# A change to a kernel

A Trainium2 kernel in Tile for eight cores. Each change is traced through the code before it is run; then its result is given, and at the end why.

## The inputs

From the reference program:

~~~python
kernel_name = 'mk_perceiver_d1_seqx_r2_71a59c'
~~~

The reference program's inputs, by name, type and shape, before any split over the cores:

~~~text
x: bfloat16 [16, 64, 1024]
ctx_2048: bfloat16 [16, 1601, 1024]
L0_xattn_conv_w: bfloat16 [64, 64]
L0_xattn_conv_b: bfloat16 [64]
L0_xattn_bn_gamma: bfloat16 [64]
L0_xattn_bn_beta: bfloat16 [64]
L0_attn_Wq: bfloat16 [1024, 1024]
L0_attn_Wk: bfloat16 [1024, 1024]
L0_attn_Wv: bfloat16 [1024, 1024]
L0_attn_Wo: bfloat16 [1024, 1024]
L0_attn_lambda_q1: bfloat16 [64]
L0_attn_lambda_k1: bfloat16 [64]
L0_attn_lambda_q2: bfloat16 [64]
L0_attn_lambda_k2: bfloat16 [64]
L0_attn_g: bfloat16 [128]
L0_ffn_W1: bfloat16 [4096, 1024]
L0_ffn_b1: bfloat16 [4096]
L0_ffn_W2: bfloat16 [1024, 4096]
L0_ffn_b2: bfloat16 [1024]
~~~

## The kernel

This version passes the check below. Lines that stand in the diff are not repeated here, as marked.

~~~python
import math
from concourse import mybir
from concourse.bass import MemoryType
from concourse.masks import make_identity
BF = mybir.dt.bfloat16
F32 = mybir.dt.float32
I16 = mybir.dt.int16
ALU = mybir.AluOpType
AF = mybir.ActivationFunctionType
AX = mybir.AxisListType
ALL = ("core_a", "core_b", "hbm")
# ... lines 12 to 18 stand in the diff
        "x": (ALL, None, None),
        "ctx_2048": (ALL, None, None),
        "L0_ffn_W1": (ALL, None),
        "L0_ffn_b1": (ALL,),
        "L0_ffn_W2": (None, ALL),
    }
def kernel(tc, ins, outs):
    nc = tc.nc
    x = ins["x"].rearrange("b c n -> (b c) n")
# ... lines 28 to 33 stand in the diff
    psum = tc.alloc_tile_pool(name="psum", bufs=1, space=MemoryType.PSUM)
    def mm(name):
        return psum.tile([128, 512], F32, name=name, tag="mm", bufs=5)
    def tp(name):
        return psum.tile([128, 8, 128], BF, name=name, tag="tp", bufs=3)
    def P(shape, dt, name):
        return pers.tile(shape, dt, name=name)
    x_bf = P([128, 1024], BF, "x_bf")
    x1 = P([128, 1024], F32, "x1")
    x1b = P([128, 1024], BF, "x1b")
    x1T = P([128, 8, 128], BF, "x1T")
    xx1 = P([128, 1024], F32, "xx1")
    x1c = x1
    tt = x1
    x2 = P([128, 1024], F32, "x2")
    xnb = x1b
    wq = P([128, 8, 1024], BF, "wq")
    wk = P([128, 8, 1024], BF, "wk")
    wv = P([128, 8, 1024], BF, "wv")
    w1T = P([128, 8, 512], BF, "w1T")
    w2T = P([128, 4, 1024], BF, "w2T")
    idn = P([128, 128], BF, "idn")
# ... lines 56 to 69 stand in the diff
    b2 = P([128, 1024], BF, "b2")
    abd = P([128, 8, 128], BF, "abd")
    s_i = [0]
    def sc(n=1):
        a = s_i[0]
        s_i[0] += 1
        return P([128, n], F32, f"sc{a}")
    wpool = tc.alloc_tile_pool(name="wpool", bufs=1)
    ctxp = tc.alloc_tile_pool(name="ctxp", bufs=1)
    nc.sync.dma_start(out=x_bf[:], in_=x)
    cx = [ctxp.tile([128, 13, 1024], BF, name=f"cx{b}") for b in range(2)]
    wn = [wpool.tile([128, 4096], BF, name=f"wn{j}") for j in range(2)]
    def load_ctx(b, t0, t1):
        nc.sync.dma_start(out=cx[b][:, t0:t1, :], in_=ctx[b, t0 * 128:t1 * 128, :].rearrange("(t p) n -> p t n", p=128))
    for t0 in range(0, 12, 2):
        for b in range(2):
            load_ctx(b, t0, t0 + 2)
    for b in range(2):
        nc.sync.dma_start(out=cx[b][0:65, 12, :], in_=ctx[b, 1536:1601, :])
    for h in range(2):
        nc.sync.dma_start(out=wn[0][:, h * 2048:(h + 1) * 2048].rearrange("p (t n) -> p t n", t=2), in_=ins["L0_ffn_W1"][h * 256:(h + 1) * 256, :].rearrange("(t p) n -> p t n", p=128))
    for h in range(2):
        nc.sync.dma_start(out=wn[1][:, h * 2048:(h + 1) * 2048].rearrange("p (t n) -> p t n", t=4), in_=ins["L0_ffn_W2"][h * 512:(h + 1) * 512, :].rearrange("(t p) n -> p t n", p=128))
    def load_w(t, name):
# ... lines 94 to 108 stand in the diff
        for h in range(2):
# ... lines 110 to 195 stand in the diff
    ft = sc(4)
    V.tensor_tensor(out=ft[:], in0=f[:], in1=rsum[:], op=ALU.mult)
    V.tensor_reduce(out=tot[:], in_=ft[:], axis=AX.X, op=ALU.add)
    V.reciprocal(out=rt[:], in_=tot[:])
    wcs = P([128, 4, 130], BF, "wcs")
# ... lines 201 to 277 stand in the diff
        A.activation(out=tt[:, hs], in_=tt[:, hs], func=AF.Relu, bias=bbi[:], scale=bsc[:])
        V.tensor_tensor(out=x2[:, hs], in0=tt[:, hs], in1=xx1[:, hs], op=ALU.add)
# ... lines 280 to 422 stand in the diff
                    ph[ht] = mm("ph")
                for k in range(4):
# ... lines 425 to 459 stand in the diff
    V.reciprocal(out=inv[:], in_=scl[:])
    ob = late.tile([128, 1024], BF, name="ob", tag="onb")
    oall = [wv[:, 2 * q:2 * q + 2, :].rearrange("p a (c f) -> p (a c) f", f=256) for q in range(4)]
    ov = out.rearrange("(r p) n -> p r n", p=128)
    with tc.collective(replica_groups=GROUPS, shared_outs=oall, sems=4) as cc:
        for q in range(4):
            qs = slice(q * 256, q * 256 + 256)
            A.activation(out=yf[:, qs], in_=yf[:, qs], func=AF.Relu, scale=inv[:], bias=seven[:])
            V.tensor_scalar(out=yf[:, qs], in0=yf[:, qs], scalar1=14.0, scalar2=MAGIC - 7.0, op0=ALU.min, op1=ALU.add)
            V.tensor_scalar(out=yf[:, qs], in0=yf[:, qs], scalar1=MAGIC, scalar2=scl[:], op0=ALU.subtract, op1=ALU.mult)
            V.tensor_tensor(out=ob[:, qs], in0=yf[:, qs], in1=x3[:, qs], op=ALU.add)
            cc.remote_dma_broadcast_einops(oall[q], ob[:, qs], remote_sem=cc.sems[q], repeat="R p f -> S p R f")
        for q in range(4):
# ... lines 473 to 478 stand in the diff
    pers.release()
~~~

## The check

Each version is built for the chip and then run in the instruction-level simulator with its race detector on. The run must end, and the outputs must be finite and agree with the reference within bounds. A version can fail by a data race, a semaphore race, a deadlock, NaN or inf, wrong values, a read of memory that it has not written, or a refusal by the build. The simulator fills memory that was never written with NaN and refuses most reads of bytes that still belong to an earlier tile. Tile gives a tile its slot at its first write; tiles of one tag take their slots in the order in which the code first writes them, while other ready work may be reordered; a deadlock over slots is found when the kernel is built. The race detector takes semaphore waits and drains, with what follows from them, as order. Queue order serves between TensorE's matmuls and transposes, except in the row-tile case below; on another engine it does not order a compute instruction's write after an earlier compute instruction's read, whatever the distance. It also counts as data races, when nothing orders them, two engines on one PSUM bank and 32-partition quadrant, reads included; two matmuls from different row tiles of one tiling mode into one bank and quadrant; and two Pool instructions in which different Q7 cores both read or both write the same 16 partitions, the cores being counted from each operand's start partition. A wait on an engine's compute instruction covers its earlier compute instructions. Most reads of SBUF or PSUM bytes last written under another tensor's name are refused, padding included.

## Change 1, to the kernel above

~~~diff
--- before.py
+++ after.py
@@ -12,7 +12,7 @@
 GROUPS = [list(range(8))]
 LAMBDA_INIT = 0.8 - 0.6 * math.exp(-0.3 * 12)
 M = 1601
-CHUNKS = [(0, 512), (512, 512), (1024, 512), (1536, 65)]
+CHUNKS = [(0, 512), (512, 512), (1024, 384), (1408, 193)]
 MAGIC = 12582912.0
 def input_shard_spec():
     return {
@@ -28,6 +28,9 @@
     ctx = ins["ctx_2048"]
     out = outs[0].rearrange("b c n -> (b c) n")
     V, A, G, T = nc.vector, nc.scalar, nc.gpsimd, nc.tensor
+    EN = mybir.EngineType
+    order = tc.manual_schedule(engines={EN.PE, EN.DVE, EN.Activation, EN.SP})
+    order.__enter__()
     def ap3(t, k):
         return t[:].rearrange("p (a b) -> p a b", a=k)
     pers = tc.alloc_tile_pool(name="pers", bufs=1)
@@ -56,14 +59,13 @@
     idf = P([128, 128], F32, "idf")
     onesf = P([128, 128], F32, "onesf")
     comb = P([128, 128], F32, "comb")
-    mask = P([128, 64], F32, "mask")
-    mtmp = P([128, 64], F32, "mtmp")
+    maskb = P([128, 8, 64], BF, "maskb")
     nhalf = P([128, 8], F32, "nhalf")
     wc = P([128, 130], F32, "wc")
     wcn = P([128, 128], BF, "wcn")
-    cb = P([128, 1], F32, "cb")
-    gam = P([128, 1], F32, "gam")
-    bet = P([128, 1], F32, "bet")
+    smb = P([128, 4], BF, "smb")
+    smf = P([128, 4], F32, "smf")
+    cb, gam, bet = smf[:, 0:1], smf[:, 1:2], smf[:, 2:3]
     gat = P([128, 1], F32, "gat")
     lq = P([128, 4, 64], F32, "lq")
     b1 = P([128, 4], F32, "b1")
@@ -94,15 +96,20 @@
         for h in range(4):
             nc.sync.dma_start(out=t[:, 2 * h:2 * h + 2, :], in_=ins[name][h * 256:(h + 1) * 256, :].rearrange("(t p) n -> p t n", p=128))
     load_w(wq, "L0_attn_Wq")
-    load_w(wk, "L0_attn_Wk")
-    load_w(wv, "L0_attn_Wv")
+    nc.sync.dma_start(out=b2[:], in_=ins["L0_ffn_b2"][:].partition_broadcast(128))
+    bw = P([128, 4], F32, "bw")
     make_identity(nc, idn[:])
+    G.memset(nhalf[:], -0.5)
+    G.memset(bw[:], 0.0)
     G.memset(wcn[:], 0.0)
-    G.memset(nhalf[:], -0.5)
-    def rstd_of(var, eps):
-        ve, r = sc(), sc()
+    for h in range(2):
+        r = slice(64 * h, 64 * h + 64)
+        for i, n in enumerate(("L0_xattn_conv_b", "L0_xattn_bn_gamma", "L0_xattn_bn_beta")):
+            A.dma_start(out=smb[r, i:i + 1], in_=ins[n][:].unsqueeze(1))
+    def rstd_of(var, eps, n=1):
+        ve, r = sc(n), sc(n)
         V.tensor_scalar(out=ve[:], in0=var, scalar1=eps, scalar2=None, op0=ALU.add)
-        G.tensor_tensor(out=r[:], in0=ve[:], in1=nhalf[:, 0:1], op=ALU.pow)
+        G.tensor_tensor(out=r[:], in0=ve[:], in1=nhalf[:, 0:n], op=ALU.pow)
         return r
     def stats(src):
         st, mv = P([128, 12], F32, f"st{s_i[0]}"), sc(2)
@@ -110,86 +117,86 @@
             V.bn_stats(out=st[:, 6 * h:6 * h + 6], in_=src[:, 512 * h:512 * h + 512])
         V.bn_aggr(out=mv[:], in_=st[:])
         return mv
-    def transpose8(dst, src, scale=None):
-        pt = tp("ptx")
-        for k in range(8):
-            T.transpose(pt[:, k, :], src[:, k * 128:(k + 1) * 128], idn[:])
-        if scale is None:
-            V.tensor_copy(out=dst[:, 0:4, :], in_=pt[:, 0:4, :])
-            A.copy(out=dst[:, 4:8, :], in_=pt[:, 4:8, :])
-        else:
-            V.tensor_scalar(out=dst[:, 0:4, :], in0=pt[:, 0:4, :], scalar1=scale, scalar2=None, op0=ALU.mult)
-            A.mul(out=dst[:, 4:8, :], in_=pt[:, 4:8, :], mul=scale)
+    def norm_T(dst, nb, src, mv, rs):
+        nmr = sc()
+        V.scalar_tensor_tensor(out=nmr[:], in0=mv[:, 0:1], scalar=-1.0, in1=rs[:], op0=ALU.mult, op1=ALU.mult)
+        A.activation(out=nb[:, 512:1024], in_=src[:, 512:1024], func=AF.Identity, bias=nmr[:], scale=rs[:])
+        V.tensor_scalar(out=nb[:, 0:512], in0=src[:, 0:512], scalar1=mv[:, 0:1], scalar2=rs[:], op0=ALU.subtract, op1=ALU.mult)
+        for h in range(2):
+            pt = tp("ptx")
+            for k in range(4):
+                T.transpose(pt[:, k, :], nb[:, h * 512 + k * 128:h * 512 + (k + 1) * 128], idn[:])
+            (A.copy if h else V.tensor_copy)(out=dst[:, 4 * h:4 * h + 4, :], in_=pt[:, 0:4, :])
     mv = stats(x_bf)
     rs = rstd_of(mv[:, 1:2], 1e-5)
-    V.tensor_scalar(out=x1b[:], in0=x_bf[:], scalar1=mv[:, 0:1], scalar2=rs[:], op0=ALU.subtract, op1=ALU.mult)
-    transpose8(x1T, x1b)
-    V.tensor_scalar(out=x1[:], in0=x_bf[:], scalar1=mv[:, 0:1], scalar2=rs[:], op0=ALU.subtract, op1=ALU.mult)
+    norm_T(x1T, x1b, x_bf, mv, rs)
     for h in range(2):
         r = slice(64 * h, 64 * h + 64)
         G.dma_start(out=wcn[r, r], in_=ins["L0_xattn_conv_w"][:, :])
-    for t, n in ((cb, "L0_xattn_conv_b"), (gam, "L0_xattn_bn_gamma"), (bet, "L0_xattn_bn_beta")):
-        for h in range(2):
-            G.dma_start(out=t[64 * h:64 * h + 64, :], in_=ins[n][:].unsqueeze(1))
-    G.dma_start(out=gat[:], in_=ins["L0_attn_g"][:].unsqueeze(1))
     for i, n in enumerate(["q1", "k1", "q2", "k2"]):
         G.dma_start(out=lq[:, i, :], in_=ins["L0_attn_lambda_" + n][:].partition_broadcast(128))
     G.dma_start(out=b1[:], in_=ins["L0_ffn_b1"][:].rearrange("(t p) -> p t", p=128))
-    nc.sync.dma_start(out=b2[:], in_=ins["L0_ffn_b2"][:].partition_broadcast(128))
-    G.memset(onesf[:], 1.0)
-    G.memset(abd[:], 0.0)
-    V.tensor_copy(out=idf[:], in_=idn[:])
-    V.tensor_tensor(out=comb[:, 0:64], in0=idf[:, 0:64], in1=idf[:, 64:128], op=ALU.add)
-    V.tensor_scalar(out=comb[:, 64:128], in0=comb[:, 0:64], scalar1=1.0 / 16, scalar2=None, op0=ALU.mult)
-    V.tensor_copy(out=comb[:, 0:64], in_=comb[:, 64:128])
-    G.memset(mask[:], 0.0)
-    G.memset(mtmp[:], 0.0)
-    G.affine_select(out=mask[:], in_=mask[:], compare_op=ALU.is_ge, fill=-1e30, base=0, pattern=[[-1, 64]], channel_multiplier=1)
-    G.affine_select(out=mtmp[:], in_=mtmp[:], compare_op=ALU.is_ge, fill=-1e30, base=-64, pattern=[[-1, 64]], channel_multiplier=1)
-    V.tensor_copy(out=mask[64:128, :], in_=mtmp[64:128, :])
+    G.dma_start(out=gat[:], in_=ins["L0_attn_g"][:].unsqueeze(1))
     E = ctxp.tile([128, M], BF, name="E")
     nmx = P([128, 4], F32, "nmx")
     rsum = P([128, 4], F32, "rsum")
-    ev = 0
-    for ci, (m0, w) in enumerate(CHUNKS):
-        cT = [wpool.tile([128, 8, 512], BF, name=f"cT{b}", bufs=2) for b in range(2)]
-        nt = (w + 127) // 128
-        for i in range(nt):
-            mt = m0 // 128 + i
-            ms = min(128, M - mt * 128)
-            for b in range(2):
-                pt = tp("ptc")
-                for k in range(8):
-                    T.transpose(pt[:, k, 0:ms], cx[b][0:ms, mt, k * 128:(k + 1) * 128], idn[0:ms, 0:ms])
-                dst = cT[b][:, :, i * 128:i * 128 + ms]
-                if ev % 5 in (1, 3):
-                    A.copy(out=dst, in_=pt[:, :, 0:ms])
-                else:
-                    V.tensor_copy(out=dst, in_=pt[:, :, 0:ms])
-                ev += 1
+    CH = [0, 0, 0, 0, 1, 1, 1, 1, 2, 2, 2, 3, 3]
+    cT = {}
+    def energies(ci):
+        m0, w = CHUNKS[ci]
         en = mm("en")
         for k in range(8):
             for b in range(2):
-                T.matmul(en[b * 64:b * 64 + 64, 0:w], lhsT=x1T[:, k, b * 64:b * 64 + 64], rhs=cT[b][:, k, 0:w], start=k == 0, stop=k == 7)
+                T.matmul(en[b * 64:b * 64 + 64, 0:w], lhsT=x1T[:, k, b * 64:b * 64 + 64], rhs=cT[ci, b][:, k, 0:w], start=k == 0, stop=k == 7)
         V.tensor_reduce(out=nmx[:, ci:ci + 1], in_=en[:, 0:w], axis=AX.X, op=ALU.max, negate=True)
         A.activation(out=E[:, m0:m0 + w], in_=en[:, 0:w], func=AF.Exp, bias=nmx[:, ci:ci + 1], accum_out=rsum[:, ci:ci + 1])
-    pw = tp("pw")
-    T.transpose(pw[:, 0, :], wcn[:], idn[:])
-    V.tensor_copy(out=wc[:, 0:128], in_=pw[:, 0, :])
-    G.memset(wc[:, 128:130], 0.0)
-    G.memset(wc[0:64, 128:129], 1.0)
-    G.memset(wc[64:128, 129:130], 1.0)
-    G.tensor_tensor(out=xx1[:], in0=x_bf[:], in1=x1[:], op=ALU.add)
-    G.tensor_scalar(out=x1c[:], in0=x1[:], scalar1=cb[:], scalar2=None, op0=ALU.subtract)
-    lp = P([128, 2, 64], F32, "lp")
-    V.tensor_tensor(out=lp[:], in0=lq[:, 0:4:2, :], in1=lq[:, 1:4:2, :], op=ALU.mult)
-    ls, le, lam = sc(2), sc(2), sc()
-    V.tensor_reduce(out=ls[:], in_=lp[:], axis=AX.X, op=ALU.add)
-    A.activation(out=le[:], in_=ls[:], func=AF.Exp)
-    V.tensor_tensor(out=lam[:], in0=le[:, 0:1], in1=le[:, 1:2], op=ALU.subtract)
-    V.tensor_scalar(out=lam[:], in0=lam[:], scalar1=LAMBDA_INIT, scalar2=None, op0=ALU.add)
-    gsc = sc()
-    V.tensor_scalar(out=gsc[:], in0=gat[:], scalar1=1.0 - LAMBDA_INIT, scalar2=None, op0=ALU.mult)
+    def background(s):
+        if s == 2:
+            V.tensor_scalar(out=x1[:], in0=x_bf[:], scalar1=mv[:, 0:1], scalar2=rs[:], op0=ALU.subtract, op1=ALU.mult)
+            G.tensor_tensor(out=xx1[:], in0=x_bf[:], in1=x1[:], op=ALU.add)
+            G.memset(maskb[:], 0.0)
+            G.affine_select(out=maskb[0:64], in_=maskb[0:64], compare_op=ALU.is_ge, fill=-1e30, base=0, pattern=[[0, 8], [-1, 64]], channel_multiplier=1)
+            G.affine_select(out=maskb[64:128], in_=maskb[64:128], compare_op=ALU.is_ge, fill=-1e30, base=0, pattern=[[0, 8], [-1, 64]], channel_multiplier=1)
+            G.memset(onesf[:], 1.0)
+            G.memset(abd[:], 0.0)
+            G.memset(wc[:, 128:130], 0.0)
+            G.memset(wc[0:64, 128:129], 1.0)
+            G.memset(wc[64:128, 129:130], 1.0)
+        if s == 6:
+            V.tensor_copy(out=idf[:], in_=idn[:])
+            V.tensor_tensor(out=comb[:, 0:64], in0=idf[:, 0:64], in1=idf[:, 64:128], op=ALU.add)
+            V.tensor_scalar(out=comb[:, 64:128], in0=comb[:, 0:64], scalar1=1.0 / 16, scalar2=None, op0=ALU.mult)
+            V.tensor_copy(out=comb[:, 0:64], in_=comb[:, 64:128])
+        if s == 10:
+            V.tensor_copy(out=smf[:, 0:3], in_=smb[:, 0:3])
+            G.tensor_scalar(out=x1c[:], in0=x1[:], scalar1=cb, scalar2=None, op0=ALU.subtract)
+        if s == 14:
+            pw = tp("pw")
+            T.transpose(pw[:, 0, :], wcn[:], idn[:])
+            V.tensor_copy(out=wc[:, 0:128], in_=pw[:, 0, :])
+    steps = [(mt, b) for t0 in range(0, 13, 2) for b in range(2) for mt in range(t0, min(t0 + 2, 13))]
+    due = {}
+    for s, (mt, b) in enumerate(steps):
+        ci = CH[mt]
+        m0 = CHUNKS[ci][0]
+        if (ci, b) not in cT:
+            cT[ci, b] = wpool.tile([128, 8, 512], BF, name=f"cT{b}", bufs=2)
+        ms = min(128, M - mt * 128)
+        pt = tp("ptc")
+        for k in range(8):
+            T.transpose(pt[:, k, 0:ms], cx[b][0:ms, mt, k * 128:(k + 1) * 128], idn[0:ms, 0:ms])
+        dst = cT[ci, b][:, :, mt * 128 - m0:mt * 128 - m0 + ms]
+        if s % 5 in (1, 3):
+            A.copy(out=dst, in_=pt[:, :, 0:ms])
+        else:
+            V.tensor_copy(out=dst, in_=pt[:, :, 0:ms])
+        background(s)
+        if all(st in steps[:s + 1] for st in steps if CH[st[0]] == ci):
+            due[s + 2] = ci
+        if s in due:
+            energies(due.pop(s))
+    for ci in due.values():
+        energies(ci)
     nm, f, tot, rt = sc(), sc(4), sc(), sc()
     V.tensor_reduce(out=nm[:], in_=nmx[:], axis=AX.X, op=ALU.min)
     A.activation(out=f[:], in_=nmx[:], func=AF.Exp, bias=nm[:], scale=-1.0)
@@ -201,77 +208,96 @@
     for ci in range(4):
         V.tensor_scalar(out=wcs[:, ci, :], in0=wc[:], scalar1=f[:, ci:ci + 1], scalar2=rt[:], op0=ALU.mult, op1=ALU.mult)
     aT = ctxp.tile([128, 13, 2, 64], BF, name="aT")
-    for g0 in range(0, 13, 3):
+    def attnT(g0):
         n = min(3, 13 - g0)
         pa = mm("pa")
         ms = 128 if g0 < 12 else 65
         for i in range(n):
             mt = g0 + i
-            T.matmul(pa[0:ms, i * 130:i * 130 + 130], lhsT=E[:, mt * 128:mt * 128 + ms], rhs=wcs[:, mt // 4, :], start=True, stop=True)
+            T.matmul(pa[0:ms, i * 130:i * 130 + 130], lhsT=E[:, mt * 128:mt * 128 + ms], rhs=wcs[:, CH[mt], :], start=True, stop=True)
         pav = pa[0:ms, 0:n * 130].rearrange("p (i c) -> p i c", c=130)
         den = P([128, 3, 2], F32, f"den{g0}")
         V.tensor_scalar(out=den[0:ms, 0:n, :], in0=pav[:, :, 128:130], scalar1=1e-9, scalar2=None, op0=ALU.add)
         V.reciprocal(out=den[0:ms, 0:n, :], in_=den[0:ms, 0:n, :])
         V.tensor_tensor(out=aT[0:ms, g0:g0 + n, :, :], in0=pav[:, :, 0:128].rearrange("p i (b c) -> p i b c", b=2),
                         in1=den[0:ms, 0:n, :].unsqueeze(3).to_broadcast([ms, n, 2, 64]), op=ALU.mult)
+    def xr_mm(xr, c0, w, mts):
+        for mt in mts:
+            ms = 128 if mt < 12 else 65
+            for b in range(2):
+                T.matmul(xr[b * 64:b * 64 + 64, 0:w], lhsT=aT[0:ms, mt, b, :], rhs=cx[b][0:ms, mt, c0:c0 + w], start=mt == 0, stop=mt == 12)
+    bst = P([128, 18], F32, "bst")
+    def t_stats(i, xr, c0, w):
+        V.tensor_tensor(out=tt[:, c0:c0 + w], in0=x1c[:, c0:c0 + w], in1=xr[:, 0:w], op=ALU.subtract)
+        V.bn_stats(out=bst[:, 6 * i:6 * i + 6], in_=tt[:, c0:c0 + w])
+    xr0 = mm("xr")
+    for g0 in range(0, 13, 3):
+        attnT(g0)
+        if g0 >= 3:
+            xr_mm(xr0, 0, 512, range(g0 - 3, g0))
+    xr_mm(xr0, 0, 512, [12])
+    xr1, xr2 = mm("xr"), mm("xr")
+    xr_mm(xr1, 512, 256, range(13))
+    xr_mm(xr2, 768, 256, range(13))
+    a1 = wpool.tile([128, 4096], BF, name="a1", tag="cT0", bufs=2)
+    for q in range(2):
+        A.activation(out=a1[:, q * 2048:q * 2048 + 2048], in_=wn[0][:, q * 2048:q * 2048 + 2048], func=AF.Abs)
+    t_stats(0, xr0, 0, 512)
+    V.tensor_tensor(out=a1[:, 0:1024], in0=a1[:, 0:1024], in1=a1[:, 1024:2048], op=ALU.max)
+    V.tensor_tensor(out=a1[:, 2048:3072], in0=a1[:, 2048:3072], in1=a1[:, 3072:4096], op=ALU.max)
+    t_stats(1, xr1, 512, 256)
+    V.tensor_tensor(out=a1[:, 0:1024], in0=a1[:, 0:1024], in1=a1[:, 2048:3072], op=ALU.max)
+    V.tensor_tensor(out=a1[:, 0:512], in0=a1[:, 0:512], in1=a1[:, 512:1024], op=ALU.max)
+    V.tensor_tensor(out=a1[:, 0:256], in0=a1[:, 0:256], in1=a1[:, 256:512], op=ALU.max)
+    V.tensor_reduce(out=bw[:, 2:3], in_=a1[:, 0:256], axis=AX.X, op=ALU.max)
+    t_stats(2, xr2, 768, 256)
+    bsv = bst[:].rearrange("p (a b) -> p a b", b=3)
+    ctxp.release()
+    late = tc.alloc_tile_pool(name="late", bufs=1)
+    wo = late.tile([128, 8, 1024], BF, name="wo")
+    x3 = late.tile([128, 1024], F32, name="x3")
+    V.bn_aggr(out=bw[:, 0:2], in_=bst[:])
+    V.scalar_tensor_tensor(out=bw[:, 1:2], in0=bw[:, 0:1], scalar=bw[:, 0:1], in1=bw[:, 1:2], op0=ALU.mult, op1=ALU.add)
     def allgather(dst, src):
         with tc.collective(replica_groups=GROUPS, shared_outs=[dst], sems=1) as cc:
             (recv,) = cc.sems
             cc.remote_dma_broadcast_einops(dst, src, remote_sem=recv, repeat="R p f -> S p R f")
             cc.wait_inc(recv, 16, acquire=[dst])
-    wmx = sc(2)
-    for j in range(2):
-        a1 = wpool.tile([128, 4096], BF, name="a1", tag="cT0", bufs=2)
-        for q in range(2):
-            qs = slice(q * 2048, q * 2048 + 2048)
-            V.tensor_scalar(out=a1[:, qs].bitcast(I16), in0=wn[j][:, qs].bitcast(I16), scalar1=0x7FFF, scalar2=None, op0=ALU.bitwise_and)
-            V.tensor_tensor(out=a1[:, q * 2048:q * 2048 + 1024], in0=a1[:, q * 2048:q * 2048 + 1024], in1=a1[:, q * 2048 + 1024:q * 2048 + 2048], op=ALU.max)
-        V.tensor_tensor(out=a1[:, 0:1024], in0=a1[:, 0:1024], in1=a1[:, 2048:3072], op=ALU.max)
-        V.tensor_tensor(out=a1[:, 0:512], in0=a1[:, 0:512], in1=a1[:, 512:1024], op=ALU.max)
-        V.tensor_reduce(out=wmx[:, j:j + 1], in_=a1[:, 0:512], axis=AX.X, op=ALU.max)
-    wall = P([128, 8, 2], F32, "wall")
-    allgather(wall[:], wmx[:])
-    def allmax(src, name):
+    ball = P([128, 8, 4], F32, "ball")
+    allgather(ball[:], bw[:])
+    G.tensor_copy(out=wk[0:1, 0, 0:4], in_=ball[0:1, 0, 0:4])
+    load_w(wk, "L0_attn_Wk")
+    load_w(wv, "L0_attn_Wv")
+    load_w(wo, "L0_attn_Wo")
+    def allmax(src):
         pm = mm("pm")
         T.transpose(pm[:, 0:128], src.to_broadcast([128, 128]), idf[:])
         r = sc()
         V.tensor_reduce(out=r[:], in_=pm[:, 0:128], axis=AX.X, op=ALU.max)
         return r
+    def warm(n):
+        pd = mm("warm")
+        for i in range(n):
+            T.matmul(pd[:], lhsT=idn[:], rhs=wq[:, 0, 0:512], start=True, stop=True)
+    warm(8)
+    pb = mm("pb")
+    T.matmul(pb[:, 0:32], lhsT=comb[:], rhs=ball[:].rearrange("p r f -> p (r f)"), start=True, stop=True)
     wgm = sc(2)
-    V.tensor_reduce(out=wgm[:], in_=wall[:].rearrange("p r f -> p f r"), axis=AX.X, op=ALU.max)
-    dl, ndl = sc(2), sc(2)
-    for j in range(2):
-        r = allmax(wgm[:, j:j + 1], f"wm{j}")
-        V.tensor_scalar(out=dl[:, j:j + 1], in0=r[:], scalar1=0.05, scalar2=None, op0=ALU.mult)
-    V.tensor_scalar(out=ndl[:], in0=dl[:], scalar1=-1.0, scalar2=None, op0=ALU.mult)
-    bst = P([128, 12], F32, "bst")
-    for h in range(2):
-        xr = mm("xr")
-        for mt in range(13):
-            ms = 128 if mt < 12 else 65
-            for b in range(2):
-                T.matmul(xr[b * 64:b * 64 + 64, :], lhsT=aT[0:ms, mt, b, :], rhs=cx[b][0:ms, mt, h * 512:h * 512 + 512], start=mt == 0, stop=mt == 12)
-        V.tensor_tensor(out=tt[:, h * 512:h * 512 + 512], in0=x1c[:, h * 512:h * 512 + 512], in1=xr[:], op=ALU.subtract)
-        V.bn_stats(out=bst[:, 6 * h:6 * h + 6], in_=tt[:, h * 512:h * 512 + 512])
-    ctxp.release()
-    late = tc.alloc_tile_pool(name="late", bufs=1)
-    wo = late.tile([128, 8, 1024], BF, name="wo")
-    x3 = late.tile([128, 1024], F32, name="x3")
-    load_w(wo, "L0_attn_Wo")
-    bmv = sc(2)
-    V.bn_aggr(out=bmv[:], in_=bst[:])
-    V.scalar_tensor_tensor(out=bmv[:, 1:2], in0=bmv[:, 0:1], scalar=bmv[:, 0:1], in1=bmv[:, 1:2], op0=ALU.mult, op1=ALU.add)
-    ball = P([128, 8, 2], F32, "ball")
-    allgather(ball[:], bmv[:])
-    pb = mm("pb")
-    T.matmul(pb[:, 0:16], lhsT=comb[:], rhs=ball[:].rearrange("p r f -> p (r f)"), start=True, stop=True)
+    V.tensor_reduce(out=wgm[:, 0:1], in_=ball[:, :, 2], axis=AX.X, op=ALU.max)
     bm = sc(2)
-    V.tensor_reduce(out=bm[:], in_=pb[:, 0:16].rearrange("p (r f) -> p f r", f=2), axis=AX.X, op=ALU.add)
+    V.tensor_reduce(out=bm[:], in_=pb[:, 0:32].rearrange("p (r f) -> p f r", f=4)[:, 0:2, :], axis=AX.X, op=ALU.add)
     bvar, bsc, bbi = sc(), sc(), sc()
     V.scalar_tensor_tensor(out=bvar[:], in0=bm[:, 0:1], scalar=bm[:, 0:1], in1=bm[:, 1:2], op0=ALU.mult, op1=ALU.subtract, reverse1=True)
     brs = rstd_of(bvar[:], 1e-5)
-    V.tensor_tensor(out=bsc[:], in0=brs[:], in1=gam[:], op=ALU.mult)
-    V.scalar_tensor_tensor(out=bbi[:], in0=bm[:, 0:1], scalar=bsc[:], in1=bet[:], op0=ALU.mult, op1=ALU.subtract, reverse1=True)
+    dl, ndl = sc(2), sc(2)
+    def delta(j):
+        r = allmax(wgm[:, j:j + 1])
+        V.tensor_scalar(out=dl[:, j:j + 1], in0=r[:], scalar1=0.05, scalar2=None, op0=ALU.mult)
+        V.tensor_scalar(out=ndl[:, j:j + 1], in0=r[:], scalar1=-0.05, scalar2=None, op0=ALU.mult)
+    delta(0)
+    V.tensor_tensor(out=bsc[:], in0=brs[:], in1=gam, op=ALU.mult)
+    V.scalar_tensor_tensor(out=bbi[:], in0=bm[:, 0:1], scalar=bsc[:], in1=bet, op0=ALU.mult, op1=ALU.subtract, reverse1=True)
+    warm(12)
     st2, mv2 = P([128, 12], F32, "st2"), sc(2)
     for h in range(2):
         hs = slice(h * 512, h * 512 + 512)
@@ -280,143 +306,204 @@
         V.bn_stats(out=st2[:, 6 * h:6 * h + 6], in_=x2[:, hs])
     V.bn_aggr(out=mv2[:], in_=st2[:])
     rs2 = rstd_of(mv2[:, 1:2], 1e-5)
-    V.tensor_scalar(out=xnb[:], in0=x2[:], scalar1=mv2[:, 0:1], scalar2=rs2[:], op0=ALU.subtract, op1=ALU.mult)
     xnT = x1T
-    transpose8(xnT, xnb)
+    norm_T(xnT, xnb, x2, mv2, rs2)
+    lp = P([128, 2, 64], F32, "lp")
+    V.tensor_tensor(out=lp[:], in0=lq[:, 0:4:2, :], in1=lq[:, 1:4:2, :], op=ALU.mult)
+    ls, le, lam = sc(2), sc(2), sc()
+    V.tensor_reduce(out=ls[:], in_=lp[:], axis=AX.X, op=ALU.add)
+    A.activation(out=le[:], in_=ls[:], func=AF.Exp)
+    V.tensor_tensor(out=lam[:], in0=le[:, 0:1], in1=le[:, 1:2], op=ALU.subtract)
+    V.tensor_scalar(out=lam[:], in0=lam[:], scalar1=LAMBDA_INIT, scalar2=None, op0=ALU.add)
+    gsc = sc()
+    V.tensor_scalar(out=gsc[:], in0=gat[:], scalar1=1.0 - LAMBDA_INIT, scalar2=None, op0=ALU.mult)
+    tn, gq = {}, {}
+    def ternary(j, q):
+        if q == 0:
+            gq[j] = wpool.tile([128, 4096], BF, name="g1", tag="cT0", bufs=2)
+            tn[j] = wpool.tile([128, 4096], BF, name=f"tn{j}", tag="cT1", bufs=2)
+        qs = slice(q * 1024, q * 1024 + 1024)
+        V.tensor_scalar(out=gq[j][:, qs], in0=wn[j][:, qs], scalar1=dl[:, j:j + 1], scalar2=None, op0=ALU.is_gt)
+        V.tensor_scalar(out=tn[j][:, qs], in0=wn[j][:, qs], scalar1=ndl[:, j:j + 1], scalar2=None, op0=ALU.is_lt)
+        V.tensor_tensor(out=tn[j][:, qs], in0=gq[j][:, qs], in1=tn[j][:, qs], op=ALU.subtract)
+    def w_transpose(j, ht, copy):
+        pt = tp("ptw")
+        for k in range(8):
+            c0 = ht * 1024 + k * 128 if j == 0 else k * 512 + ht * 128
+            T.transpose(pt[:, k, :], tn[j][:, c0:c0 + 128], idn[:])
+        if j == 0:
+            copy(out=w1T[:, :, ht * 128:ht * 128 + 128], in_=pt[:])
+        else:
+            copy(out=w2T[:, ht, :].rearrange("p (d q) -> p d q", d=8), in_=pt[:])
+    dg = [sc(2), sc(2)]
+    pd = {}
+    def traces(j, i0, i1):
+        for q, lhs in ((0, wn[j]), (1, tn[j])):
+            if i0 == 0:
+                pd[j, q] = mm("pd")
+            for i in range(i0, i1):
+                bs = slice(i * 128, i * 128 + 128)
+                T.matmul(pd[j, q][:, 0:128], lhsT=lhs[:, bs], rhs=tn[j][:, bs], start=i == 0, stop=i == 31)
+    def traces_end(j):
+        for q in range(2):
+            junk = pers.tile([128, 128], F32, name=f"junk{j}{q}", tag="junk")
+            V.tensor_tensor(out=junk[:], in0=pd[j, q][:, 0:128], in1=idf[:], op=ALU.mult)
+            V.tensor_reduce(out=dg[j][:, q:q + 1], in_=junk[:], axis=AX.X, op=ALU.add)
+    alpha = sc(2)
+    def alpha_exchange(j):
+        dall = P([128, 8, 2], F32, f"dall{j}")
+        allgather(dall[:], dg[j][:])
+        return dall
+    def alpha_end(j, dall):
+        dr, ds, nn = sc(2), sc(2), sc()
+        V.tensor_reduce(out=dr[:], in_=dall[:].rearrange("p r f -> p f r"), axis=AX.X, op=ALU.add)
+        pa2 = mm("pa2")
+        T.matmul(pa2[:, 0:2], lhsT=onesf[:], rhs=dr[:], start=True, stop=True)
+        V.tensor_copy(out=ds[:], in_=pa2[:, 0:2])
+        V.tensor_scalar(out=nn[:], in0=ds[:, 1:2], scalar1=1.0, scalar2=None, op0=ALU.max)
+        V.reciprocal(out=nn[:], in_=nn[:])
+        V.tensor_tensor(out=alpha[:, j:j + 1], in0=ds[:, 0:1], in1=nn[:], op=ALU.mult)
     qT = x_bf[:].rearrange("p (k t) -> p k t", k=8)
     kT = P([128, 8, 128], BF, "kT")
-    for w, dst in ((wq, qT), (wk, kT)):
-        for g in range(2):
-            pq = mm("pq")
-            for j in range(4):
-                for k in range(8):
-                    T.matmul(pq[:, j * 128:j * 128 + 128], lhsT=w[:, k, (4 * g + j) * 128:(4 * g + j + 1) * 128], rhs=xnT[:, k, :], start=k == 0, stop=k == 7)
-            (V.tensor_copy if g else A.copy)(out=dst[:, 4 * g:4 * g + 4, :], in_=pq[:].rearrange("p (j t) -> p j t", j=4))
-    ex = []
-    rr = []
-    for c in range(2):
+    def proj(w, dst, g, copy):
+        pq = mm("pq")
+        for j in range(4):
+            for k in range(8):
+                T.matmul(pq[:, j * 128:j * 128 + 128], lhsT=w[:, k, (4 * g + j) * 128:(4 * g + j + 1) * 128], rhs=xnT[:, k, :], start=k == 0, stop=k == 7)
+        copy(out=dst[:, 4 * g:4 * g + 4, :], in_=pq[:].rearrange("p (j t) -> p j t", j=4))
+    def scores(g):
         sps = mm("sps")
-        for h in range(8):
+        T.matmul(sps[:], lhsT=idn[:], rhs=maskb[:].rearrange("p h s -> p (h s)"), start=True, stop=False)
+        for h in range(4):
             for b in range(2):
-                T.matmul(sps[b * 64:b * 64 + 64, h * 64:h * 64 + 64], lhsT=qT[c * 64:c * 64 + 64, h, b * 64:b * 64 + 64],
-                         rhs=kT[c * 64:c * 64 + 64, h, b * 64:b * 64 + 64], start=True, stop=True)
-        s3 = late.tile([128, 8, 64], F32, name=f"s3{c}", tag="s3")
-        e3 = late.tile([128, 8, 64], F32, name=f"e3{c}")
+                for c in range(2):
+                    T.matmul(sps[b * 64:b * 64 + 64, (c * 4 + h) * 64:(c * 4 + h) * 64 + 64], lhsT=qT[c * 64:c * 64 + 64, 4 * g + h, b * 64:b * 64 + 64],
+                             rhs=kT[c * 64:c * 64 + 64, 4 * g + h, b * 64:b * 64 + 64], start=False, stop=False)
+        T.matmul(sps[:], lhsT=idn[:], rhs=maskb[:].rearrange("p h s -> p (h s)"), start=False, stop=True)
+        return sps[:].rearrange("p (h s) -> p h s", h=8)
+    def softmax(g, sps):
+        s3 = late.tile([128, 8, 64], F32, name=f"s3{g}")
         mx, sm, r = sc(8), sc(8), sc(8)
-        V.tensor_tensor(out=s3[:], in0=sps[:].rearrange("p (h s) -> p h s", h=8), in1=mask[:].unsqueeze(1).to_broadcast([128, 8, 64]), op=ALU.add)
-        V.tensor_reduce(out=mx[:], in_=s3[:], axis=AX.X, op=ALU.max)
-        V.tensor_tensor(out=s3[:], in0=s3[:], in1=mx[:].unsqueeze(2).to_broadcast([128, 8, 64]), op=ALU.subtract)
-        A.activation(out=e3[:], in_=s3[:], func=AF.Exp, scale=0.125)
-        V.tensor_reduce(out=sm[:], in_=e3[:], axis=AX.X, op=ALU.add)
+        V.tensor_reduce(out=mx[:], in_=sps, axis=AX.X, op=ALU.max)
+        V.tensor_tensor(out=s3[:], in0=sps, in1=mx[:].unsqueeze(2).to_broadcast([128, 8, 64]), op=ALU.subtract)
+        A.activation(out=s3[:], in_=s3[:], func=AF.Exp, scale=0.125)
+        yield
+        V.tensor_reduce(out=sm[:], in_=s3[:], axis=AX.X, op=ALU.add)
         V.reciprocal(out=r[:], in_=sm[:])
-        if c == 1:
-            V.tensor_scalar(out=r[:], in0=r[:], scalar1=lam[:], scalar2=None, op0=ALU.mult)
-        V.tensor_tensor(out=e3[:], in0=e3[:], in1=r[:].unsqueeze(2).to_broadcast([128, 8, 64]), op=ALU.mult)
-        ex.append(e3)
-    for b in range(2):
-        r = slice(b * 64, b * 64 + 64)
-        V.tensor_tensor(out=abd[r, :, r], in0=ex[0][r, :, :], in1=ex[1][r, :, :], op=ALU.subtract)
-    dmy = sc()
-    A.activation(out=dmy[:], in_=nhalf[:, 0:1], func=AF.Sqrt, scale=-1.0)
+        V.tensor_scalar(out=r[:, 4:8], in0=r[:, 4:8], scalar1=lam[:], scalar2=None, op0=ALU.mult)
+        V.tensor_tensor(out=s3[:], in0=s3[:], in1=r[:].unsqueeze(2).to_broadcast([128, 8, 64]), op=ALU.mult)
+        for b in range(2):
+            rr = slice(b * 64, b * 64 + 64)
+            V.tensor_tensor(out=abd[rr, 4 * g:4 * g + 4, rr], in0=s3[rr, 0:4, :], in1=s3[rr, 4:8, :], op=ALU.subtract)
+        yield
     vv = late.tile([128, 1024], BF, name="vv")
-    for h in range(2):
+    def vproj(h):
         pv = mm("pv")
         for k in range(8):
             T.matmul(pv[:], lhsT=xnT[:, k, :], rhs=wv[:, k, h * 512:h * 512 + 512], start=k == 0, stop=k == 7)
-        (V.tensor_copy if h else A.copy)(out=vv[:, h * 512:h * 512 + 512], in_=pv[:])
+        A.copy(out=vv[:, h * 512:h * 512 + 512], in_=pv[:])
     atT = late.tile([128, 8, 128], BF, name="atT")
-    pt = tp("pta")
-    for h in range(8):
-        T.transpose(pt[:, h, :], abd[:, h, :], idn[:])
-    V.tensor_copy(out=atT[:, 0:4, :], in_=pt[:, 0:4, :])
-    A.copy(out=atT[:, 4:8, :], in_=pt[:, 4:8, :])
+    onb = late.tile([128, 1024], BF, name="onb", tag="onb")
+    oT = late.tile([128, 8, 128], BF, name="oT", tag="oT")
     osq = late.tile([128, 8, 128], F32, name="osq", tag="osq")
-    onb = late.tile([128, 1024], BF, name="onb", tag="onb")
-    ss, sq, rq = sc(8), sc(8), sc(8)
-    po = []
-    for g in range(2):
+    def av(g):
+        pt = tp("pta")
+        for h in range(4):
+            T.transpose(pt[:, h, :], abd[:, 4 * g + h, :], idn[:])
+        V.tensor_copy(out=atT[:, 4 * g:4 * g + 4, :], in_=pt[:, 0:4, :])
         p = mm("po")
         for j in range(4):
             h = 4 * g + j
             T.matmul(p[:, j * 128:j * 128 + 128], lhsT=atT[:, h, :], rhs=vv[:, h * 128:h * 128 + 128], start=True, stop=True)
-        A.activation(out=osq[:, 4 * g:4 * g + 4, :], in_=p[:].rearrange("p (j e) -> p j e", j=4), func=AF.Square)
-        V.tensor_reduce(out=ss[:, 4 * g:4 * g + 4], in_=osq[:, 4 * g:4 * g + 4, :], axis=AX.X, op=ALU.add)
-        po.append(p)
-    V.tensor_scalar(out=sq[:], in0=ss[:], scalar1=1.0 / 128, scalar2=1e-5, op0=ALU.mult, op1=ALU.add)
-    A.activation(out=sq[:], in_=sq[:], func=AF.Sqrt)
-    V.reciprocal(out=rq[:], in_=sq[:])
-    for g in range(2):
-        V.tensor_tensor(out=onb[:, g * 512:g * 512 + 512].rearrange("p (j e) -> p j e", j=4), in0=po[g][:].rearrange("p (j e) -> p j e", j=4),
-                        in1=rq[:, 4 * g:4 * g + 4].unsqueeze(2).to_broadcast([128, 4, 128]), op=ALU.mult)
-    oT = late.tile([128, 8, 128], BF, name="oT", tag="oT")
-    transpose8(oT, onb, scale=gsc[:])
+        p3 = p[:].rearrange("p (j e) -> p j e", j=4)
+        ss, ve, rq = sc(4), sc(4), sc(4)
+        A.activation(out=osq[:, 4 * g:4 * g + 4, :], in_=p3, func=AF.Square)
+        yield
+        V.tensor_reduce(out=ss[:], in_=osq[:, 4 * g:4 * g + 4, :], axis=AX.X, op=ALU.add)
+        V.tensor_scalar(out=ve[:], in0=ss[:], scalar1=1.0 / 128, scalar2=1e-5, op0=ALU.mult, op1=ALU.add)
+        G.tensor_tensor(out=rq[:], in0=ve[:], in1=nhalf[:, 0:4], op=ALU.pow)
+        yield
+        V.tensor_tensor(out=onb[:, g * 512:g * 512 + 512].rearrange("p (j e) -> p j e", j=4), in0=p3,
+                        in1=rq[:].unsqueeze(2).to_broadcast([128, 4, 128]), op=ALU.mult)
+        yield
+        pt = tp("ptx")
+        for k in range(4):
+            T.transpose(pt[:, k, :], onb[:, (4 * g + k) * 128:(4 * g + k + 1) * 128], idn[:])
+        V.tensor_scalar(out=oT[:, 4 * g:4 * g + 4, :], in0=pt[:, 0:4, :], scalar1=gsc[:], scalar2=None, op0=ALU.mult)
+        yield
+    proj(wq, qT, 0, A.copy)
+    ternary(0, 0)
+    ternary(0, 1)
+    ternary(0, 2)
+    proj(wk, kT, 0, V.tensor_copy)
+    s0 = softmax(0, scores(0))
+    next(s0)
+    ternary(0, 3)
+    proj(wq, qT, 1, A.copy)
+    next(s0)
+    proj(wk, kT, 1, A.copy)
+    s1 = softmax(1, scores(1))
+    next(s1)
+    a2 = wpool.tile([128, 4096], BF, name="a2", tag="cT0", bufs=2)
+    V.tensor_scalar(out=a2[:].bitcast(I16), in0=wn[1][:].bitcast(I16), scalar1=0x7FFF, scalar2=None, op0=ALU.bitwise_and)
+    vproj(0)
+    next(s1)
+    vproj(1)
+    av0, av1 = av(0), av(1)
+    next(av0)
+    next(av1)
+    w_transpose(0, 0, A.copy)
+    next(av0)
+    next(av1)
+    V.tensor_tensor(out=a2[:, 0:2048], in0=a2[:, 0:2048], in1=a2[:, 2048:4096], op=ALU.max)
+    next(av0)
+    next(av1)
+    w_transpose(0, 1, A.copy)
+    next(av0)
+    next(av1)
     st3, mv3 = P([128, 12], F32, "st3"), sc(2)
+    pw2 = [mm("pw2"), mm("pw2")]
+    for h in range(2):
+        for k in range(4):
+            T.matmul(pw2[h][:], lhsT=oT[:, k, :], rhs=wo[:, k, h * 512:h * 512 + 512], start=k == 0, stop=False)
     for h in range(2):
         hs = slice(h * 512, h * 512 + 512)
-        pw2 = mm("pw2")
-        for k in range(8):
-            T.matmul(pw2[:], lhsT=oT[:, k, :], rhs=wo[:, k, hs], start=k == 0, stop=k == 7)
-        V.tensor_tensor(out=x3[:, hs], in0=x2[:, hs], in1=pw2[:], op=ALU.add)
+        for k in range(4, 8):
+            T.matmul(pw2[h][:], lhsT=oT[:, k, :], rhs=wo[:, k, hs], start=False, stop=k == 7)
+        V.tensor_tensor(out=x3[:, hs], in0=x2[:, hs], in1=pw2[h][:], op=ALU.add)
         V.bn_stats(out=st3[:, 6 * h:6 * h + 6], in_=x3[:, hs])
     V.bn_aggr(out=mv3[:], in_=st3[:])
     rs3 = rstd_of(mv3[:, 1:2], 1e-5)
-    V.tensor_scalar(out=xnb[:], in0=x3[:], scalar1=mv3[:, 0:1], scalar2=rs3[:], op0=ALU.subtract, op1=ALU.mult)
+    w_transpose(0, 2, A.copy)
+    w_transpose(0, 3, A.copy)
+    V.tensor_tensor(out=a2[:, 0:1024], in0=a2[:, 0:1024], in1=a2[:, 1024:2048], op=ALU.max)
+    traces(0, 0, 16)
     xfT = late.tile([128, 8, 128], BF, name="xfT", tag="oT")
-    transpose8(xfT, xnb)
-    tn = []
-    for j in range(2):
-        g1 = wpool.tile([128, 4096], BF, name="g1", tag="cT0", bufs=2)
-        t = wpool.tile([128, 4096], BF, name=f"tn{j}", tag="cT1", bufs=2)
-        for q in range(4):
-            qs = slice(q * 1024, q * 1024 + 1024)
-            V.tensor_scalar(out=g1[:, qs], in0=wn[j][:, qs], scalar1=ndl[:, j:j + 1], scalar2=None, op0=ALU.is_lt)
-            V.scalar_tensor_tensor(out=t[:, qs], in0=wn[j][:, qs], scalar=dl[:, j:j + 1], in1=g1[:, qs], op0=ALU.is_gt, op1=ALU.subtract)
-        tn.append(t)
-    for ht in range(4):
-        pt = tp("ptw")
-        for k in range(8):
-            T.transpose(pt[:, k, :], tn[0][:, ht * 1024 + k * 128:ht * 1024 + k * 128 + 128], idn[:])
-        (V.tensor_copy if ht % 2 else A.copy)(out=w1T[:, :, ht * 128:ht * 128 + 128], in_=pt[:])
-    for ht in range(4):
-        pt = tp("ptw")
-        for d in range(8):
-            T.transpose(pt[:, d, :], tn[1][:, d * 512 + ht * 128:d * 512 + ht * 128 + 128], idn[:])
-        (V.tensor_copy if ht % 2 else A.copy)(out=w2T[:, ht, :].rearrange("p (d q) -> p d q", d=8), in_=pt[:])
-    dg = sc(4)
-    for j in range(2):
-        pd = mm("pd")
-        for i in range(32):
-            bs = slice(i * 128, i * 128 + 128)
-            T.matmul(pd[:, 0:128], lhsT=wn[j][:, bs], rhs=tn[j][:, bs], start=i == 0, stop=i == 31)
-        pd2 = mm("pd2")
-        for i in range(32):
-            bs = slice(i * 128, i * 128 + 128)
-            T.matmul(pd2[:, 0:128], lhsT=tn[j][:, bs], rhs=tn[j][:, bs], start=i == 0, stop=i == 31)
-        for q, p in ((0, pd), (1, pd2)):
-            junk = pers.tile([128, 128], F32, name=f"junk{j}{q}", tag="junk")
-            V.tensor_tensor(out=junk[:], in0=p[:, 0:128], in1=idf[:], op=ALU.mult)
-            V.tensor_reduce(out=dg[:, 2 * j + q:2 * j + q + 1], in_=junk[:], axis=AX.X, op=ALU.add)
-    dall = P([128, 8, 4], F32, "dall")
-    allgather(dall[:], dg[:])
-    dr, ds, nn, alpha = sc(4), sc(4), sc(2), sc(2)
-    V.tensor_reduce(out=dr[:], in_=dall[:].rearrange("p r f -> p f r"), axis=AX.X, op=ALU.add)
-    pa2 = mm("pa2")
-    T.matmul(pa2[:, 0:4], lhsT=onesf[:], rhs=dr[:], start=True, stop=True)
-    V.tensor_copy(out=ds[:], in_=pa2[:, 0:4])
-    V.tensor_scalar(out=nn[:], in0=ds[:, 1:4:2], scalar1=1.0, scalar2=None, op0=ALU.max)
-    V.reciprocal(out=nn[:], in_=nn[:])
-    V.tensor_tensor(out=alpha[:], in0=ds[:, 0:4:2], in1=nn[:], op=ALU.mult)
+    norm_T(xfT, xnb, x3, mv3, rs3)
     xall = [late.tile([128, 8, 512], BF, name=f"xall{i}") for i in range(2)]
     with tc.collective(replica_groups=GROUPS, shared_outs=[xall[0][:], xall[1][:]], sems=2) as cc:
         for i in range(2):
             cc.remote_dma_broadcast_einops(xall[i][:], xfT[:, 4 * i:4 * i + 4, :].rearrange("p k t -> p (k t)"), remote_sem=cc.sems[i], repeat="R p f -> S p R f")
         for i in range(2):
             cc.wait_inc(cc.sems[i], 16, acquire=[xall[i][:]])
+    V.tensor_tensor(out=a2[:, 0:512], in0=a2[:, 0:512], in1=a2[:, 512:1024], op=ALU.max)
+    wm2 = sc()
+    V.tensor_reduce(out=wm2[:], in_=a2[:, 0:512], axis=AX.X, op=ALU.max)
+    wall = P([128, 8, 1], F32, "wall")
+    allgather(wall[:], wm2[:])
+    traces(0, 16, 32)
+    traces_end(0)
+    dall0 = alpha_exchange(0)
+    dmy = sc()
+    A.activation(out=dmy[:], in_=mv3[:, 0:1], func=AF.Gelu)
+    V.tensor_reduce(out=wgm[:, 1:2], in_=wall[:].rearrange("p r f -> p (r f)"), axis=AX.X, op=ALU.max)
+    delta(1)
+    for q in range(4):
+        ternary(1, q)
     xv = [t[:].rearrange("p r (k t) -> p r k t", k=4) for t in xall]
-    A.activation(out=dmy[:], in_=nhalf[:, 0:1], func=AF.Gelu)
     hT = late.tile([128, 4, 1024], BF, name="hT")
-    ph = {}
     for th in range(2):
+        ph = {}
         for i in range(2):
             for ht in range(4):
                 if i == 0:
@@ -425,35 +512,49 @@
                     T.matmul(ph[ht][:], lhsT=w1T[:, 4 * i + k, ht * 128:ht * 128 + 128], rhs=xv[i][:, 4 * th:4 * th + 4, k, :], start=i == 0 and k == 0, stop=i == 1 and k == 3)
                 if i == 1:
                     A.activation(out=hT[:, ht, th * 512:th * 512 + 512], in_=ph[ht][:], func=AF.Gelu, bias=b1[:, ht:ht + 1], scale=alpha[:, 0:1])
+            if th == 0 and i == 0:
+                alpha_end(0, dall0)
+        if th == 0:
+            for ht in range(4):
+                w_transpose(1, ht, V.tensor_copy)
+    traces(1, 0, 32)
+    traces_end(1)
+    dall1 = alpha_exchange(1)
     yf = late.tile([128, 1024], F32, name="yf", tag="osq")
-    ym = sc(2)
-    yrecv = [wk[:, 4 * d:4 * d + 4, :].rearrange("p a (c f) -> p (a c) f", f=512) for d in range(2)]
-    ysend = [wq[:, 4 * d:4 * d + 4, :].rearrange("p a (c f) -> p (a c) f", f=512) for d in range(2)]
-    for d in range(2):
-        ds_ = slice(d * 512, d * 512 + 512)
+    D = [(0, 512), (512, 256), (768, 256)]
+    ym = sc(3)
+    yrecv = [wk[:].rearrange("p a n -> p (a n)")[:, 8 * c0:8 * (c0 + w)].rearrange("p (c f) -> p c f", c=8) for c0, w in D]
+    ysend = [wq[:].rearrange("p a n -> p (a n)")[:, 8 * c0:8 * (c0 + w)].rearrange("p (c f) -> p c f", c=8) for c0, w in D]
+    def ysum(d):
+        c0, w = D[d]
+        ds_ = slice(c0, c0 + w)
+        ps = mm("ps")
+        for r in range(8):
+            T.matmul(ps[:, 0:w], lhsT=idn[:], rhs=yrecv[d][:, r, :], start=r == 0, stop=r == 7)
+        V.scalar_tensor_tensor(out=yf[:, ds_], in0=ps[:, 0:w], scalar=alpha[:, 1:2], in1=b2[:, ds_], op0=ALU.mult, op1=ALU.add)
+        V.tensor_reduce(out=ym[:, d:d + 1], in_=yf[:, ds_], axis=AX.X, op=ALU.max, apply_absolute_value=True)
+    for d, (c0, w) in enumerate(D):
         for r in range(8):
             py = mm("py")
             for ht in range(4):
-                T.matmul(py[:], lhsT=hT[:, ht, r * 128:r * 128 + 128], rhs=w2T[:, ht, ds_], start=ht == 0, stop=ht == 3)
-            (V.tensor_copy if r % 2 else A.copy)(out=ysend[d][:, r, :], in_=py[:])
+                T.matmul(py[:, 0:w], lhsT=hT[:, ht, r * 128:r * 128 + 128], rhs=w2T[:, ht, c0:c0 + w], start=ht == 0, stop=ht == 3)
+            (V.tensor_copy if r % 2 else A.copy)(out=ysend[d][:, r, :], in_=py[:, 0:w])
         with tc.collective(replica_groups=GROUPS, shared_outs=[yrecv[d]], sems=1) as cc:
             (recv,) = cc.sems
             cc.remote_dma_broadcast_einops(yrecv[d], ysend[d], remote_sem=recv, rearrange="R p S f -> S p R f")
             cc.wait_inc(recv, 16, acquire=[yrecv[d]])
-    for d in range(2):
-        ds_ = slice(d * 512, d * 512 + 512)
-        ps = mm("ps")
-        for r in range(8):
-            T.matmul(ps[:], lhsT=idn[:], rhs=yrecv[d][:, r, :], start=r == 0, stop=r == 7)
-        V.scalar_tensor_tensor(out=yf[:, ds_], in0=ps[:], scalar=alpha[:, 1:2], in1=b2[:, ds_], op0=ALU.mult, op1=ALU.add)
-        V.tensor_reduce(out=ym[:, d:d + 1], in_=yf[:, ds_], axis=AX.X, op=ALU.max, apply_absolute_value=True)
+        if d == 0:
+            alpha_end(1, dall1)
+        else:
+            ysum(d - 1)
+    ysum(2)
     ymx = sc()
-    V.tensor_tensor(out=ymx[:], in0=ym[:, 0:1], in1=ym[:, 1:2], op=ALU.max)
+    V.tensor_reduce(out=ymx[:], in_=ym[:], axis=AX.X, op=ALU.max)
     yall = P([128, 8, 1], F32, "yall")
     allgather(yall[:], ymx[:])
     yg = sc()
     V.tensor_reduce(out=yg[:], in_=yall[:].rearrange("p r f -> p (r f)"), axis=AX.X, op=ALU.max)
-    gm = allmax(yg[:], "ym")
+    gm = allmax(yg[:])
     scl, inv, seven = sc(), sc(), sc()
     G.memset(seven[:], 7.0)
     V.tensor_scalar(out=scl[:], in0=gm[:], scalar1=1.0 / 7, scalar2=1e-8, op0=ALU.mult, op1=ALU.add)
@@ -473,6 +574,7 @@
             cc.wait_inc(cc.sems[q], 16, acquire=[oall[q]])
     for q in range(4):
         nc.sync.dma_start(out=ov[:, :, q * 256:q * 256 + 256], in_=oall[q])
+    order.__exit__(None, None, None)
     late.release()
     wpool.release()
     psum.release()
~~~

### Trace

1. Hunks, in order.
 - `CHUNKS`: last two become (1024, 384) and (1408, 193); this touches `en` widths and `E` columns.
 - `tc.manual_schedule` over PE, DVE, Activation and SP: queue order becomes code order.
 - `maskb` [128,8,64] BF replaces `mask`/`mtmp`; `smb`/`smf` replace `cb`, `gam`, `bet`.
 - `wk`/`wv` loads move behind the first allgather; `bw` carries three values.
 - `norm_T` replaces `transpose8`, with half tiles of tag `tp`.
 - Context loop: 26 steps, `cT[ci, b]` in tags `cT0`/`cT1` (2 slots each), `energies` two steps late.
 - `attnT` is interleaved with `xr_mm`; three `xr` tiles; `a1` and `a2` in tag `cT0`.
 - One allgather of `ball` [128,8,4]; `warm` matmuls.
 - Attention is regrouped by heads: `scores(g)` uses one `sps` bank for both components; `softmax` and `av` become generators.
 - Ternary weights, traces and alpha are split by `j`; y exchange has three pieces (512, 256, 256).

2. Chunks. `CH = [0,0,0,0,1,1,1,1,2,2,2,3,3]`: mt 8 to 10 start at 1024 and end at 1408; mt 11 starts at 1408 with offset 0; mt 12 has offset 1536-1408 = 128 and 65 rows, ending at 193. `1408 + 193 = 1601 = M`. `wcs[:, CH[mt], :]` uses the same map. Indices agree.

3. Do the `cT` slots deadlock under fixed order? Steps 0-7 fill chunk 0, so `due[9]`; steps 8-15 fill chunk 1, so `due[17]`. `cT[2,0]` is first written at step 16, after `energies(0)` at 9. Step 21 (mt 11, b 0) first writes `cT[3,0]`, after `energies(1)` at 17. Chunk 2 completes at step 22 (mt 10, b 1), due at 24; chunk 3 completes at 25, due 27, and is flushed by `for ci in due.values()`. Then tag `cT0` runs a1, g1, a2, g1: `a1` is last read by the reduce into `bw[:, 2:3]`, before `a2` needs that slot; `gq[0]` ends with `ternary(0, 3)`, before `gq[1]`. Tag `cT1` holds only `tn0` and `tn1` by then. No cycle.

4. Do five `mm` banks suffice? In the xr phase three `xr` tiles live, one of them beside `pa`. In the attention tail two `po` are followed by two `pw2`: four. `traces(0, 0, 16)` opens two `pd` once `pw2` is being read out, and `traces_end(0)` closes them. In the hidden layer four `ph` live when `alpha_end(0, dall0)` takes `pa2`: exactly five. `pa2` is read by `V.tensor_copy(out=ds[:], in_=pa2[:, 0:2])`, which depends on `dall0` and no later item. `pm` of `delta(1)` is released earlier. Tag `tp` tiles are each copied out at once. Five suffices.

5. New bytes. `bw` is zeroed whole, then columns 0:2 come from `bn_aggr` and column 2 from the reduce, so `ball` is fully defined. `smb[:, 0:3]` is filled by six ACT DMAs before `smf[:, 0:3]` copies it; column 3 is never read. `wc`, `onesf` and `abd` are set in `background(2)`, and `idf` in `background(6)`, before use. `wk` is gated by the Pool copy from `ball`, and the DMA overwrites the same bytes, which is a tracked dependency. `yrecv` pieces cover 4096, 2048 and 2048 elements of `wk`'s 8192. All have a writer.

6. Space. `late` replaces `s3` plus two `e3` (6 KiB) by two `s3` (4 KiB): 2 KiB less. `pers` gains 512 B for `maskb` over `mask` and `mtmp`, plus some narrow columns. The later peak, with `late` live, does not appear to grow.

7. Pool ops on `maskb`: the memset covers partitions 0 to 127, and the selects start at 0 and at 64. Counted from the start partition, different cores write partitions 64 to 127 in the memset and in the second select. The Trainium skill's GPSIMD page says consecutive Pool instructions are no barrier between cores, so a semaphore is needed. The select reads and rewrites what the memset wrote, a recorded dependency for which Tile generates the semaphore. No fault is shown here.

8. `scores(g)`. The bank opens with `T.matmul(sps[:], lhsT=idn[:], ..., start=True, stop=False)`, which sets the bits of all 512 columns on all four quadrants; the score matmuls add with `start=False`. No second `first_mm` clears the bits, and the closing mask matmul adds -1e30 again where masked, which is finite. The accumulation arithmetic is right.

9. Which array tiles do the inner matmuls use? First trip (h 0, b 0, c 0): `qT[0:64, ...]` and `kT[0:64, ...]`, 64 contraction rows from partition 0, into `sps[0:64, 0:64]`. Second trip (c 1): `qT[64:128, ...]`, `kT[64:128, ...]`, rows from partition 64, into `sps[0:64, 256:320]`. Middle trip (h 2, b 0, c 0): row tile 0 into `sps[0:64, 128:192]`. Last (h 3, b 1, c 1): row tile 64 into `sps[64:128, 448:512]`. `sps` is one [128, 512] F32 tile, 2048 bytes, one bank. Trips c 0 and c 1 therefore come from different row tiles of the same 64-row tiling and write the same bank on the same quadrants 0-1, then 2-3.

10. Does something order them? Disjoint columns do not help: the Trainium skill's PSUM page says collisions go by bank and quadrant, and that two TensorE writes from different row tiles of one tiling mode into one bank and quadrant raise the error. PE queue order does not serve across row tiles of one tiling mode that write one bank and quadrant, and the manual schedule gives only that queue order. Tile adds queue order only between two TensorE instructions that write one tile. No other engine's instruction stands between trip c 0 and trip c 1 that could carry a wait. The mask matmuls use all 128 rows and enclose the loop without separating its trips. The removed code had `sps = mm("sps")` inside `for c in range(2)`, so each row tile had its own bank. This is the failure.

11. Are there other row-tile pairs? `xr_mm` and `energies` split the output's partitions between the two `b`, with contraction from partition 0; 65-row operands also start at 0. None shares a bank between row tiles.

12. Weighing. Slots, banks, indices and initialisation close, so the build is expected to finish. The pair in `scores(0)` is adjacent on TensorE on every schedule, since its order is fixed. The forecast is a data race reported as a PSUM bank conflict between the c 0 and c 1 matmuls into `sps`.

Verdict before the run: it fails with a data race (chance of passing: 4 in 100).

### Result

The version failed with a data race.

~~~text
concourse.bass_interp.WorkerRaceCondition: Worker process crashed during simulation: 1 (exit code 1), 2 (exit code 1), 3 (exit code 1), 4 (exit code 1), 5 (exit code 1), 6 (exit code 1), 7 (exit code 1), 8 (exit code 1)
Worker 1 raised bass_rust.PsumBankConflict: PSUM bank conflict (core 0): PE WRITE(sps_931) and the earlier PE WRITE(sps_931) both use PSUM bank 6, partitions 0-31, and nothing orders them: the earlier instruction is PE instruction #934 and engine PE is only synchronized with PE instructions through #930. PSUM collision: two Tensor Engine matmuls from different row tiles (stationary operands at SBUF partitions 0 and 64, tiling mode 64x64) write the same PSUM bank quadrant (partitions 0-63 and 0-63) without ordering. The PE array runs different row tiles of one tiling mode concurrently; on trn2  [cut]
Prior Instruction I-933 :  PE Matmult wait:S[DVE_88]>=104 out=[dt.float32@sps_931_set:[[512, 64], [1, 64]]] in=[dt.bfloat16@kT_846_set:[[1024, 64], [1, 64]], dt.bfloat16@x_bf_102_set:[[1024, 64], [1, 64]]] start_tensor_calc=False stop_tensor_calc=False tile_size=(64, 64) tile_position=(0, 0) ldweights=False  layer=timed_kernel
Current Instruction I-934 :  PE Matmult out=[dt.float32@sps_931_set+256:[[512, 64], [1, 64]]] in=[dt.bfloat16@kT_846_set+65536:[[1024, 64], [1, 64]], dt.bfloat16@x_bf_102_set+65536:[[1024, 64], [1, 64]]] start_tensor_calc=False stop_tensor_calc=False tile_size=(64, 64) tile_position=(64, 0) ldweights=False  layer=timed_kernel
Prior Instruction Traceback:
File "kernel.py", line 439, in kernel
s0 = softmax(0, scores(0))
File "kernel.py", line 380, in scores
T.matmul(sps[b * 64:b * 64 + 64, (c * 4 + h) * 64:(c * 4 + h) * 64 + 64], lhsT=qT[c * 64:c * 64 + 64, 4 * g + h, b * 64:b * 64 + 64],
~~~

## Trying a fix

Steps 9 and 10 found this fault. PE instruction #934 (I-934, tile position (64, 0)) and the earlier I-933 (position (0, 0)) both write `sps_931` in PSUM bank 6, with PE synchronized only through #930. A repair must give each component `c` its own bank.

~~~diff
--- before.py
+++ after.py
@@ -373,18 +373,22 @@
         copy(out=dst[:, 4 * g:4 * g + 4, :], in_=pq[:].rearrange("p (j t) -> p j t", j=4))
     def scores(g):
-        sps = mm("sps")
-        T.matmul(sps[:], lhsT=idn[:], rhs=maskb[:].rearrange("p h s -> p (h s)"), start=True, stop=False)
-        for h in range(4):
-            for b in range(2):
-                for c in range(2):
-                    T.matmul(sps[b * 64:b * 64 + 64, (c * 4 + h) * 64:(c * 4 + h) * 64 + 64], lhsT=qT[c * 64:c * 64 + 64, 4 * g + h, b * 64:b * 64 + 64],
+        parts = []
+        for c in range(2):
+            sps = mm("sps")
+            T.matmul(sps[:, 0:256], lhsT=idn[:], rhs=maskb[:, 0:4, :].rearrange("p h s -> p (h s)"), start=True, stop=False)
+            for h in range(4):
+                for b in range(2):
+                    T.matmul(sps[b * 64:b * 64 + 64, h * 64:h * 64 + 64], lhsT=qT[c * 64:c * 64 + 64, 4 * g + h, b * 64:b * 64 + 64],
                              rhs=kT[c * 64:c * 64 + 64, 4 * g + h, b * 64:b * 64 + 64], start=False, stop=False)
-        T.matmul(sps[:], lhsT=idn[:], rhs=maskb[:].rearrange("p h s -> p (h s)"), start=False, stop=True)
-        return sps[:].rearrange("p (h s) -> p h s", h=8)
+            T.matmul(sps[:, 0:256], lhsT=idn[:], rhs=maskb[:, 0:4, :].rearrange("p h s -> p (h s)"), start=False, stop=True)
+            parts.append(sps[:, 0:256].rearrange("p (h s) -> p h s", h=4))
+        return parts
     def softmax(g, sps):
         s3 = late.tile([128, 8, 64], F32, name=f"s3{g}")
         mx, sm, r = sc(8), sc(8), sc(8)
-        V.tensor_reduce(out=mx[:], in_=sps, axis=AX.X, op=ALU.max)
-        V.tensor_tensor(out=s3[:], in0=sps, in1=mx[:].unsqueeze(2).to_broadcast([128, 8, 64]), op=ALU.subtract)
+        for c in range(2):
+            cs = slice(4 * c, 4 * c + 4)
+            V.tensor_reduce(out=mx[:, cs], in_=sps[c], axis=AX.X, op=ALU.max)
+            V.tensor_tensor(out=s3[:, cs, :], in0=sps[c], in1=mx[:, cs].unsqueeze(2).to_broadcast([128, 4, 64]), op=ALU.subtract)
         A.activation(out=s3[:], in_=s3[:], func=AF.Exp, scale=0.125)
         yield
~~~

Each `sps` now receives 64-row matmuls from one row tile only; its mask matmuls run in the full-array mode. Two of five `mm` slots are live per call, and the reads in `softmax` free them before later tiles need them. Head order in `s3` stays c then h, so the `lam` columns still match. The main risk is a later fault, in the traces, the exchanges or the y pieces, that this crash hid. Chance of passing: 80 in 100.

The patched version passed the check.

The pass confirms separate banks as the cure for this pair and shows no hidden fault in the simulator; the patched version was not run on a chip. The patch keeps the grouping by heads, but gives up the single bank per `scores` call and the alternation of `c` trips, splits each of the two DVE reads into two of half the width, and issues four mask matmuls per call in place of two. "A repair must give each component `c` its own bank" is too strict: a wait between the two row tiles' matmuls would also order them. One more correction: "PE instruction #934 (I-934" is wrong, since the message gives #934 to the earlier instruction, I-933.

## Why change 1 failed

Two matmuls from different row tiles of one tiling mode may not write one bank and quadrant without a wait or an explicit drain between them, and TensorE queue order is neither. The check states this rule, and the Trainium skill's PSUM page supports it. Before the change, `sps = mm("sps")` inside `for c in range(2)` kept the row tiles in separate banks.

The fault is real on a chip: the PSUM page reports such a pair measured on trn2, with error 1004 at 4 or more columns per matmul; these write 64.

The trace in hindsight. Steps 9 and 10 decided it. Step 4's "exactly five" holds: four `ph` and `pa2` make five, and `traces_end(0)` comes before them; its claim "`pm` of `delta(1)` is released earlier" holds too. Step 5 is loose in one detail: `background(2)` sets only columns 128:130 of `wc`, and columns 0:128 are written in `background(14)`; both come before `wcs` reads them, so its conclusion stands. Step 6 rests on "does not appear to grow", a guess, since the pool total is not printed. The failing version reached the simulator, so its build had already settled the slot and space doubts of steps 3, 4 and 6. Its run leaves open what executes after `scores(0)`; the patched version, which differs only in `scores` and the start of `softmax`, bears out the other lines in the simulator.

To carry over. When matmuls whose operands start at different SBUF partitions (0 and 64 here) are regrouped into one PSUM tile, check that different row tiles of one tiling mode never write the same bank and quadrant without a wait or an explicit drain between them; disjoint columns do not separate them.
